# A change to a kernel

A Trainium2 kernel in raw Bass. Each change is traced through the code before it is run; then its result is given, and at the end why.

## The inputs

From the reference program:

~~~python
kernel_name = 'mk_conv_preact_d2_conv_nchw128_fa776f'
_drawn_inputs = setup_inputs
def setup_inputs(seed: int = 0):
    np.random.seed(seed)
    _w = jnp.asarray
    def _rec_inputs():
        import jax
        import jax.numpy as jnp
        _gk = jax.random.key(seed)
        x = -0.0003929 + 0.9999 * jax.random.normal(jax.random.fold_in(_gk, 1), (8, 128, 128, 128), jnp.float32)
        return x
    x = _rec_inputs()
    def _L0_conv_setup():
        import jax, jax.numpy as jnp
        import numpy as np
        HEADS = 4
        DIM_HEAD = 32
        DIM = 128
        HIDDEN = HEADS * DIM_HEAD
        key = jax.random.key(seed)
        k1, k2, k3, k4 = jax.random.split(key, 4)
        B, C, H, W = (8, DIM, 128, 128)
        x = jax.random.normal(k1, (B, C, H, W), dtype=jnp.float32)
        w_qkv = jax.random.normal(k2, (3 * HIDDEN, DIM), dtype=jnp.float32) * (1.0 / np.sqrt(DIM))
        w_out = jax.random.normal(k3, (DIM, HIDDEN), dtype=jnp.float32) * (1.0 / np.sqrt(HIDDEN))
        b_out = jax.random.normal(k4, (DIM,), dtype=jnp.float32) * 0.01
        return {'x': x, 'w_qkv': w_qkv, 'w_out': w_out, 'b_out': b_out}
    _L0_conv_all = _L0_conv_setup()
    _L0_conv_in = {k: v for k, v in _L0_conv_all.items() if k in ('w_qkv', 'w_out', 'b_out', )}
    del _L0_conv_all
    def _L1_conv_setup():
        import jax, jax.numpy as jnp
        import numpy as np
        K = 3
        OUT = 128
        PAD = K // 2
        key = jax.random.key(seed)
        k1, k2 = jax.random.split(key)
        x = jax.random.normal(k1, (32, 128, 56, 56), dtype=jnp.float32)
        weight = jax.random.normal(k2, (K * K * OUT, 128), dtype=jnp.float32) * 0.05
        return {'x': x, 'weight': weight}
    _L1_conv_all = _L1_conv_setup()
    _L1_conv_in = {k: v for k, v in _L1_conv_all.items() if k in ('weight', )}
    del _L1_conv_all
    return {
        "x": x,
        "L0_conv_w_qkv": _L0_conv_in["w_qkv"],
        "L0_conv_w_out": _L0_conv_in["w_out"],
        "L0_conv_b_out": _L0_conv_in["b_out"],
        "L1_conv_weight": _L1_conv_in["weight"],
    }
def setup_inputs(seed=0):
    import zlib
    import numpy as np
    out = dict(_drawn_inputs(seed))
    spreads = {}
    factors = {'L0_conv_b_out': 6.295}
    for name, (base, spread) in spreads.items():
        noise = np.random.default_rng([zlib.crc32(name.encode()), seed]).standard_normal(out[name].shape)
        drawn = base * np.exp(spread * noise) if base else spread * noise
        out[name] = jnp.asarray(drawn.astype(out[name].dtype))
    for name, factor in factors.items():
        out[name] = (out[name] * factor).astype(out[name].dtype)
    return out
~~~

## The kernel

This version passes the check below. Parts that the changes do not touch are left out, as marked.

~~~python
from contextlib import ExitStack
import numpy as np
import concourse.bass as bass
import concourse.mybir as mybir
IMAGES, CH, HEIGHT, WIDTH = 8, 128, 128, 128
PIXELS = HEIGHT * WIDTH
GROUPS = 32
HEADS = 4
KSIZE = 3
EPS = 1e-5
CHUNK = 512
TILES = PIXELS // CHUNK
SUB = CHUNK // 128
LOADS = 8
PER_LOAD = TILES // LOADS
CT = 2 * CHUNK
CTILES = PIXELS // CT
MACROS = CTILES // 2
PAIRS = CT // (2 * WIDTH)
UNITS = 4
M1, M2, M0, M3 = range(UNITS)
PADDED = WIDTH + 2
COLUMNS = (0, 2, 1)
ONES = 1
GRAM = ONES + CH
HUGE = 3.0e38
W_PIECES = [(M1, 0, 1), (M1, 1, 2), (M1, 2, 3), (M2, 0, 2), (M2, 2, 3), (M0, 0, 3), (M3, 0, 3)]
NEXT_UNIT_AT = 3
CHAIN = 4
ATTEND = range(2, 5)
PER_SLOT = 3
FIRST_PROJECTION = 20
PROJECTED = (3, 3, 3, 3, 3, 3, 3, 3, 3, 3, 2)
EARLY = (0, 3, 3, 2, 3, 3, 3, 3, 3, 3)
STATISTICS = (0, 2, 2, 2, 0)
# ... lines 36 to 45 left out
    slot = 4 * macro + tile - FIRST_PROJECTION
# ... lines 47 to 55 left out
def early_statistics(macro, tile):
    slot = 4 * macro + tile - FIRST_PROJECTION
    return range(sum(EARLY[:slot]), sum(EARLY[:slot + 1])) if 0 <= slot < len(EARLY) else ()
def build(nc, x, w_key, w_value, w_query, w_out, b_out, w_top, w_middle, w_bottom, identity, group_mean, head_mask, out):
    f32, f32r = mybir.dt.float32, mybir.dt.float32r
    ALU, ACT = mybir.AluOpType, mybir.ActivationFunctionType
    ctx = ExitStack()
    with ctx:
        def sb(name, shape, dt=f32):
            return ctx.enter_context(nc.sbuf_tensor(name, shape, dt))
        def ps(name, shape):
            return ctx.enter_context(nc.psum_tensor(name, shape, f32))
        def sem(name):
            return ctx.enter_context(nc.semaphore(name))
        x_img = sb("x_img", [CH, PIXELS])
        x1_img = sb("x1_img", [CH, PIXELS])
        t_rows = sb("t_rows", [CH, UNITS, PAIRS, WIDTH])
        win_hi = sb("win_hi", [CH, UNITS, PAIRS, PADDED], f32r)
        win_lo = sb("win_lo", [CH, UNITS, PAIRS, PADDED], f32r)
        wc_raw = sb("wc_raw", [CH, UNITS, KSIZE * CH])
        wc_g1 = sb("wc_g1", [CH, KSIZE * CH])
        wc_mid = sb("wc_mid", [CH, 2, CH])
        wc_hi = sb("wc_hi", [CH, UNITS, KSIZE * CH], f32r)
        wc_lo = sb("wc_lo", [CH, UNITS, KSIZE * CH], f32r)
        m1_sb = sb("m1_sb", [CH, CHUNK])
        out_stage = sb("out_stage", [CH, 2, CT])
        xc = sb("xc", [CH, 2, CHUNK])
        xs_hi = sb("xs_hi", [CH, 2, CHUNK], f32r)
        xs_lo = sb("xs_lo", [CH, 2, CHUNK], f32r)
        e_chunk = sb("e_chunk", [CH, 2, CHUNK])
        et = sb("et", [128, 2, SUB, CH])
        xt = sb("xt", [128, 2, SUB, GRAM])
        gram = sb("gram", [CH, GRAM])
        neg_max = sb("neg_max", [CH, 4])
        alpha = sb("alpha", [CH, 4])
        wk_raw = sb("wk_raw", [CH, CH])
        wv_sb = sb("wv_sb", [CH, CH])
        wq_sb = sb("wq_sb", [CH, CH])
        wo_sb = sb("wo_sb", [CH, CH])
        ident = sb("ident", [CH, CH])
        half_ident = sb("half_ident", [CH, CH])
        gmat = sb("gmat", [CH, CH])
        mask = sb("mask", [CH, CH])
        wk_tmp = sb("wk_tmp", [CH, CH])
        wk_hi = sb("wk_hi", [CH, CH], f32r)
        wk_lo = sb("wk_lo", [CH, CH], f32r)
        chain_sb = sb("chain_sb", [CH, CH])
        a_full = sb("a_full", [CH, CH])
        x_stats = sb("x_stats", [CH, TILES * 6])
        x1_stats = sb("x1_stats", [CH, TILES * 6])
        moments = sb("moments", [CH, 2, 2])
        shift = sb("shift", [CH, 1])
        x1_shift2 = sb("x1_shift2", [CH, 1])
        x1_mean = sb("x1_mean", [CH, 1])
        dev = sb("dev", [CH, 2])
        var_in = sb("var_in", [CH, 2])
        var_eps = sb("var_eps", [CH, 2])
        rstd = sb("rstd", [CH, 2])
        minus_half = sb("minus_half", [CH, 1])
        b_sb = sb("b_sb", [CH, 1])
        x1_bias = sb("x1_bias", [CH, 1])
        out_bias = sb("out_bias", [CH, 1])
        denom_inv = sb("denom_inv", [CH, 1])
        conv_ps = ps("conv_ps", [CH, 2, CHUNK])
        proj_ps = ps("proj_ps", [CH, 2, CHUNK])
        xt_ps = ps("xt_ps", [128, CHUNK])
        et_ps = ps("et_ps", [128, CHUNK])
        gram_ps = ps("gram_ps", [CH, CHUNK])
        small_ps = ps("small_ps", [CH, CHUNK])
        mean_ps, var_ps, mat_ps = small_ps[:, 0:1], small_ps[:, 4:5], small_ps[:, 128:128 + CH]
        weights_loaded = sem("weights_loaded")
        constants_set = sem("constants_set")
        x_loaded = [sem(f"x_loaded{g}") for g in range(LOADS)]
        stage_free = [sem(f"stage_free{s}") for s in range(2)]
        moments_ready = sem("moments_ready")
        mean_done = sem("mean_done")
        shift_ready = sem("shift_ready")
        var_in_ready = sem("var_in_ready")
        var_done = sem("var_done")
        var_eps_ready = sem("var_eps_ready")
        rstd_ready = sem("rstd_ready")
        start_set = sem("start_set")
        wk_ready = sem("wk_ready")
        xc_ready = sem("xc_ready")
        key_hi_ready = sem("key_hi_ready")
        key_lo_ready = sem("key_lo_ready")
        key_done = sem("key_done")
        max_ready = sem("max_ready")
        exp_ready = sem("exp_ready")
        alpha_ready = sem("alpha_ready")
        xt_done = sem("xt_done")
        et_done = sem("et_done")
        xt_ready = sem("xt_ready")
        et_ready = sem("et_ready")
        gram_done = sem("gram_done")
        gram_added = sem("gram_added")
        chain_in = sem("chain_in")
        chain_out = sem("chain_out")
# ... lines 154 to 158 left out
        win_hi_ready = sem("win_hi_ready")
        win_lo_ready = sem("win_lo_ready")
        wc_mid_ready = sem("wc_mid_ready")
        wc_hi_ready = sem("wc_hi_ready")
        wc_lo_ready = sem("wc_lo_ready")
        unit_done = sem("unit_done")
        m1_taken = sem("m1_taken")
        m2_taken = sem("m2_taken")
        y_made = sem("y_made")
        out_bias_ready = sem("out_bias_ready")
        weights_combined = sem("weights_combined")
        dve_settled = sem("dve_settled")
        DVE_STEPS = 7
        def x_chunk(j):
            return x_img[:, bass.ds(j * CHUNK, CHUNK)]
        def x1_chunk(j):
            return x1_img[:, bass.ds(j * CHUNK, CHUNK)]
        def rows(ap):
            return ap.rearrange("c (r w) -> c r w", w=WIDTH)
        def row_pairs(start, pairs=PAIRS):
            return x1_img[:, bass.ds(start, 2 * pairs * WIDTH)].rearrange("c (p two w) -> c two p w", two=2, w=WIDTH)
        def stage_rows(slot, which):
            return out_stage[:, slot, :].rearrange("c (p two w) -> c two p w", two=2, w=WIDTH)[:, which]
        def next_units(i, tile, last_round):
            t = 2 * i + tile // 2
            if tile % 2 == 0:
                return [(t, M0), (t, M3)]
            if last_round and tile == 3:
                return []
            return [(t + 1, M1), (t + 1, M2)]
        def places(work):
            if ("chain", 0) in work:
                return None, (4, 5), 4
            if not work or work[0][0] == "stats":
                return 0, (0, 0), 0
            if ("first", 0) in work:
                return 0, (2, 3), 3
            if ("scale",) in work:
                return 0, (1, 1), 1
            if ("mean",) in work:
                return 0, (1, 2), 2
            return {2: (0, (0, 1), 1), 3: (0, (0, 1), 2), 6: (1, (1, 2), 4)}.get(len(work), (0, (0, 0), 0))
        def known(t, value):
            return isinstance(t, int) and t == value
        def blocks(ap):
            return ap.rearrange("n (s c) -> n s c", c=CH)
        def image_steps(engine, macro_step, transition):
            def step(q, conv, attend):
                def macro(i):
                    macro_step(i, q, conv, attend)
# ... lines 209 to 226 left out
        def work_of(i, tile, attend):
            if not attend:
                return []
            if not isinstance(i, int):
                first = (i - ATTEND.start) * (4 * PER_SLOT)
                return [("attend", first + k, k) for k in range(PER_SLOT * tile, PER_SLOT * (tile + 1))]
            return attention_work(i, tile)
        def more(j, ahead):
            return not isinstance(j, int) or j + ahead < TILES
        block = ctx.enter_context(nc.Block())
        @block.sync
        def _(sp):
            def load(q, g):
                sp.dma_start(x_img[:, g * PER_LOAD * CHUNK:(g + 1) * PER_LOAD * CHUNK],
                             x[q, :, g * PER_LOAD * CHUNK:(g + 1) * PER_LOAD * CHUNK]).then_inc(x_loaded[g], 16)
            def reload(q, g):
                sp.wait_ge(proj_in_ready, TILES * (q - 1) + PER_LOAD * (g + 1))
                load(q, g)
            def store(p, u, slot):
                sp.wait_ge(y_made, 2 * CTILES * p + 2 * u + 2)
                sp.dma_start(out[p, :, bass.ds(u * CT, CT)], out_stage[:, slot, :]).then_inc(stage_free[slot], 16)
            def early_stores(p, count):
                with sp.Fori(0, count // 2) as v:
                    store(p, 2 * v, 0)
                    store(p, 2 * v + 1, 1)
# ... lines 252 to 255 left out
            def late(p, reloading):
                q = p + 2
                for what, n in [("s", 8), ("s", 9), ("r", 0), ("r", 1), ("s", 10), ("r", 2), ("s", 11), ("r", 3),
                                ("r", 4), ("s", 12), ("r", 5), ("s", 13), ("r", 6), ("r", 7), ("s", 14), ("s", 15)]:
                    if what == "s":
                        store(p, n, n % 2)
                    elif reloading:
                        reload(q, n)
# ... lines 264 to 272 left out
        def _(pe):
            def three(ps_out, w_hi, w_lo, m_hi, m_lo, start, stop):
                pe.matmul(ps_out, w_hi, m_hi, start=start, stop=False)
                pe.matmul(ps_out, w_hi, m_lo, start=False, stop=False)
                return pe.matmul(ps_out, w_lo, m_hi, start=False, stop=stop)
            def conv_part(p, i, tile, part, parts):
# ... lines 279 to 281 left out
                for unit, c in entries[len(entries) * part // parts:len(entries) * (part + 1) // parts]:
                    if c == 0:
# ... lines 284 to 286 left out
                        elif unit == M3:
                            pe.wait_ge(m2_taken, CTILES * p + t + 1)
                        elif not known(t, 0):
                            pe.wait_ge(y_made, 2 * (CTILES * p + t - 1) + unit - M1 + 1)
                    if known(t, 0):
                        for n, (piece_unit, c0, _) in enumerate(W_PIECES):
                            if (piece_unit, c0) == (unit, c):
                                pe.wait_ge(wc_lo_ready, len(W_PIECES) * p + n + 1)
                    w = slice(c * CH, (c + 1) * CH)
                    dx = COLUMNS[c]
                    last = three(rows(conv_ps[:, unit % 2, :]), wc_hi[:, unit, w], wc_lo[:, unit, w],
                                 win_hi[:, unit, :, dx:dx + WIDTH], win_lo[:, unit, :, dx:dx + WIDTH],
                                 c == 0, c == KSIZE - 1)
                    if c == KSIZE - 1:
                        last.then_inc(unit_done, 1)
            def key(q, j, slot):
                pe.wait_ge(key_lo_ready, TILES * q + j + 1)
                three(proj_ps[:, slot, :], wk_hi[:, :], wk_lo[:, :], xs_hi[:, slot, :], xs_lo[:, slot, :],
                      True, True).then_inc(key_done, 1)
            def turn_x(q, j, slot):
                pe.wait_ge(xc_ready, TILES * q + j + 1)
                if not (isinstance(j, int) and j == 0):
                    pe.wait_ge(xt_ready, TILES * q + j)
                for s in range(SUB):
                    last = pe.transpose(xt_ps[:, s * 128:(s + 1) * 128], xc[:, slot, s * 128:(s + 1) * 128], ident[:, :])
                last.then_inc(xt_done, 1)
            def turn_e(q, j, slot):
                pe.wait_ge(exp_ready, TILES * q + j + 1)
                if not (isinstance(j, int) and j == 0):
                    pe.wait_ge(et_ready, TILES * q + j)
                for s in range(SUB):
                    last = pe.transpose(et_ps[:, s * 128:(s + 1) * 128], e_chunk[:, slot, s * 128:(s + 1) * 128], ident[:, :])
                last.then_inc(et_done, 1)
            def gram_product(q, j, slot):
                pe.wait_ge(xt_ready, TILES * q + j + 1)
                pe.wait_ge(et_ready, TILES * q + j + 1)
                pe.wait_ge(gram_added, (TILES + 1) * q + j + 1)
                for s in range(SUB):
                    last = pe.matmul(gram_ps[:, 0:GRAM], et[:, slot, s, :], xt[:, slot, s, :],
                                     start=(s == 0), stop=(s == SUB - 1))
                last.then_inc(gram_done, 1)
            def chain(q, n):
                pe.wait_ge(chain_in, CHAIN * q + n + 1)
                if n == 0:
                    last = pe.transpose(mat_ps, gram[:, ONES:ONES + CH], ident[:, :])
                elif n == 1:
                    last = pe.matmul(mat_ps, wv_sb[:, :], chain_sb[:, :], start=True, stop=True)
                elif n == 2:
                    last = pe.matmul(mat_ps, chain_sb[:, :], wo_sb[:, :], start=True, stop=True)
                else:
                    last = pe.matmul(mat_ps, wq_sb[:, :], chain_sb[:, :], start=True, stop=True)
                last.then_inc(chain_out, 1)
            def project(q, j):
                if j == 0:
                    pe.wait_ge(a_ready, q + 1)
                pe.wait_ge(proj_in_ready, TILES * q + j + 1)
                if j >= 2:
                    pe.wait_ge(x1_ready, TILES * q + j - 1)
                pe.matmul(proj_ps[:, j % 2, :], a_full[:, :], xc[:, j % 2, :], start=True, stop=True).then_inc(proj_done, 1)
            def macro_step(i, q, conv, attend):
                for tile in range(4):
# ... lines 348 to 350 left out
                    for part in range(parts):
# ... lines 352 to 362 left out
                        elif w == ("first", 0):
                            pe.wait_ge(wk_ready, q + 1)
                            key(q, 0, 0)
                            turn_x(q, 0, 0)
# ... lines 367 to 378 left out
                        elif w[0] == "mean":
                            pe.wait_ge(moments_ready, 2 * q + norm + 1)
                            pe.matmul(mean_ps, gmat[:, :], moments[:, norm, 0:1], start=True, stop=True).then_inc(mean_done, 1)
                        elif w[0] == "variance":
                            pe.wait_ge(var_in_ready, 2 * q + norm + 1)
                            pe.matmul(var_ps, gmat[:, :], var_in[:, norm:norm + 1], start=True, stop=True).then_inc(var_done, 1)
            pe.wait_ge(weights_loaded, 16 * 11)
            pe.wait_ge(constants_set, 4)
            image_steps(pe, macro_step, lambda q, conv, attend: None)
        @block.scalar
        def _(act):
            for dst, src in ((ident, identity), (gmat, group_mean), (mask, head_mask), (wk_raw, w_key), (wv_sb, w_value),
                             (wq_sb, w_query), (wo_sb, w_out), (b_sb, b_out), (wc_raw[:, M0, :], w_top), (wc_g1, w_middle),
                             (wc_raw[:, M3, :], w_bottom)):
                act.dma_start(dst[:, :], src).then_inc(weights_loaded, 16)
            for slot in range(2):
                act.sem_inc(stage_free[slot], 16)
            def exp_chunk(q, j, k):
                act.wait_ge(max_ready, TILES * q + j + 1)
                act.activation(e_chunk[:, k % 2, :], proj_ps[:, k % 2, :], ACT.Exp, bias=neg_max[:, k % 4:k % 4 + 1],
                               scale=-1.0).then_inc(exp_ready, 1)
                act.activation(alpha[:, k % 4:k % 4 + 1], neg_max[:, (k - 1) % 4:(k - 1) % 4 + 1], ACT.Exp,
                               bias=neg_max[:, k % 4:k % 4 + 1], scale=-1.0).then_inc(alpha_ready, 1)
            def key_hi(q, j, slot):
                act.wait_ge(xc_ready, TILES * q + j + 1)
                if not (isinstance(j, int) and j < 2):
                    act.wait_ge(key_done, TILES * q + j - 1)
                act.activation(xs_hi[:, slot, :], xc[:, slot, :], ACT.Identity).then_inc(key_hi_ready, 1)
            def take_xt(q, j, slot):
                act.wait_ge(xt_done, TILES * q + j + 1)
                act.activation(xt[:, slot, :, ONES:GRAM], blocks(xt_ps[:, :]), ACT.Identity).then_inc(xt_ready, 1)
            def take_et(q, j, slot):
                act.wait_ge(et_done, TILES * q + j + 1)
                act.activation(et[:, slot, :, :], blocks(et_ps[:, :]), ACT.Identity).then_inc(et_ready, 1)
            def proj_in(q, j):
                if j >= 2:
                    act.wait_ge(proj_done, TILES * q + j - 1)
                else:
                    act.wait_ge(key_done, TILES * q + TILES - 1 + j)
                    act.wait_ge(xt_done, TILES * q + TILES - 1 + j)
                act.activation(xc[:, j % 2, :], x_chunk(j), ACT.Identity, bias=shift[:, 0:1]).then_inc(proj_in_ready, 1)
            def take_x1(q, conv, j):
                act.wait_ge(proj_done, TILES * q + j + 1)
                if conv:
                    act.wait_ge(rows_made, UNITS * (CTILES * (q - 1) + min((j + 1) // 2, CTILES - 1) + 1))
                act.activation(x1_chunk(j), proj_ps[:, j % 2, :], ACT.Identity, bias=x1_bias[:, 0:1]).then_inc(x1_ready, 1)
            def window_hi(p, t, unit, fresh=False):
                u = UNITS * (CTILES * p + t) + unit
                act.wait_ge(rows_made, u + 1)
                if not fresh:
                    act.wait_ge(unit_done, u - UNITS + 1)
                act.activation(win_hi[:, unit, :, 1:1 + WIDTH], t_rows[:, unit, :, :], ACT.Identity,
                               bias=x1_shift2[:, 0:1] if unit == M2 else 0.0).then_inc(win_hi_ready, 1)
            def take_m1(p, t):
                act.wait_ge(unit_done, UNITS * (CTILES * p + t) + M1 + 1)
                if not known(t, 0):
                    act.wait_ge(m2_taken, CTILES * p + t)
                act.activation(m1_sb[:, :], conv_ps[:, M1 % 2, :], ACT.Identity).then_inc(m1_taken, 1)
            def macro_step(i, q, conv, attend):
                last_round = isinstance(i, int) and i == MACROS - 1
                for tile in range(4):
                    work = work_of(i, tile, attend)
                    sums_at, windows_at, middle_at = places(work)
                    prepared = next_units(i, tile, last_round) if conv else []
                    for n, w in enumerate(work or [("rest",)]):
                        for (t, unit), at in zip(prepared, windows_at):
                            if n == at and not (known(t, 0) and unit == M0):
                                window_hi(q - 1, t, unit, fresh=known(t, 0))
                        if conv and n == middle_at and tile % 2 == 0:
                            take_m1(q - 1, 2 * i + tile // 2)
                        if w[0] == "attend":
                            j, k = w[1], w[2]
                            if more(j, 1):
                                take_xt(q, j + 1, (k + 1) % 2)
                            if more(j, 3):
                                key_hi(q, j + 3, (k + 3) % 2)
                            if more(j, 1):
                                take_et(q, j + 1, (k + 1) % 2)
                            if more(j, 2):
                                exp_chunk(q, j + 2, k + 2)
                        elif w[0] == "centre":
                            act.wait_ge(shift_ready, 2 * q + 1)
                            act.activation(xc[:, 0, :], x_chunk(0), ACT.Identity, bias=shift[:, 0:1]).then_inc(xc_ready, 1)
                            act.activation(xc[:, 1, :], x_chunk(1), ACT.Identity, bias=shift[:, 0:1]).then_inc(xc_ready, 1)
                        elif w[0] == "scale":
                            key_hi(q, 0, 0)
                            key_hi(q, 1, 1)
                        elif w == ("first", 0):
                            exp_chunk(q, 0, 0)
                            take_xt(q, 0, 0)
                        elif w == ("first", 1):
                            exp_chunk(q, 1, 1)
                            key_hi(q, 2, 0)
                        elif w == ("first", 2):
                            take_et(q, 0, 0)
                        elif w == ("chain", 0):
                            proj_in(q, 0)
                            proj_in(q, 1)
                        elif w[0] == "project":
                            take_x1(q, conv, w[1])
                            if more(w[1], 2):
                                proj_in(q, w[1] + 2)
            def transition(q, conv, attend):
                if attend:
                    window_hi(q, 0, M1, fresh=not conv)
                    act.wait_ge(shift_ready, 2 * q + 2)
                    window_hi(q, 0, M2, fresh=not conv)
                    act.wait_ge(rstd_ready, 2 * q + 2)
                    for n, (unit, c0, c1) in enumerate(W_PIECES):
                        w = slice(c0 * CH, c1 * CH)
                        if n == len(W_PIECES) - 1:
                            window_hi(q, 0, M0, fresh=not conv)
                        if conv:
                            act.wait_ge(unit_done, UNITS * (CTILES * q - 1) + unit + 1)
                        if unit in (M1, M2) and c0 == KSIZE - 1:
                            act.wait_ge(wc_mid_ready, 2 * q + unit - M1 + 1)
                            act.activation(wc_hi[:, unit, w], wc_mid[:, unit, :], ACT.Identity).then_inc(wc_hi_ready, 1)
                        else:
                            act.activation(wc_hi[:, unit, w], wc_raw[:, unit, w], ACT.Identity,
                                           scale=rstd[:, 1:2]).then_inc(wc_hi_ready, 1)
            act.wait_ge(constants_set, 4)
            act.wait_ge(weights_loaded, 16 * 11)
            image_steps(act, macro_step, transition)
        @block.vector
        def _(dve):
            steps = [0]
            def settle(q, instruction):
                steps[0] += 1
                instruction.then_inc(dve_settled, 1)
                dve.wait_ge(dve_settled, DVE_STEPS * q + steps[0])
            def group_norm(q, norm, stage):
                n = 2 * q + norm + 1
                if stage == "gather":
                    if norm == 0:
                        dve.memset(neg_max[:, 3:4], HUGE).then_inc(start_set, 1)
                    else:
                        dve.memset(gram[:, :], 0.0).then_inc(gram_added, 1)
                    dve.bn_aggr(moments[:, norm, :], (x1_stats if norm else x_stats)[:, :]).then_inc(moments_ready, 1)
                elif stage == "mean":
                    dve.wait_ge(mean_done, n)
                    dve.wait_ge(moments_ready, n)
                    if norm == 0:
                        dve.tensor_scalar(shift[:, :], mean_ps, -1.0, None, ALU.mult).then_inc(shift_ready, 1)
                    else:
                        dve.tensor_scalar(x1_shift2[:, :], mean_ps, -2.0, None, ALU.mult)
                        dve.tensor_copy(x1_mean[:, :], mean_ps).then_inc(shift_ready, 1)
                    settle(q, dve.tensor_tensor(dev[:, norm:norm + 1], moments[:, norm, 0:1], mean_ps, ALU.subtract))
                    dve.scalar_tensor_tensor(out=var_in[:, norm:norm + 1], in0=dev[:, norm:norm + 1],
                                             scalar=dev[:, norm:norm + 1], in1=moments[:, norm, 1:2],
                                             op0=ALU.mult, op1=ALU.add).then_inc(var_in_ready, 1)
                else:
                    dve.wait_ge(var_done, n)
                    dve.tensor_scalar(var_eps[:, norm:norm + 1], var_ps, EPS, None, ALU.add).then_inc(var_eps_ready, 1)
            def x_statistics(q, j):
                if j % PER_LOAD == 0:
                    dve.wait_ge(x_loaded[j // PER_LOAD], 16 * (q + 1))
                return dve.bn_stats(x_stats[:, 6 * j:6 * j + 6], x_chunk(j))
            def centre(q, j, slot):
                if not (isinstance(j, int) and j < 2):
                    dve.wait_ge(xt_done, TILES * q + j - 1)
                dve.tensor_scalar(xc[:, slot, :], x_chunk(j), shift[:, 0:1], None, ALU.add).then_inc(xc_ready, 1)
            def running_max(q, j, k):
                dve.wait_ge(key_done, TILES * q + j + 1)
                if not (isinstance(j, int) and j == 0):
                    dve.wait_ge(max_ready, TILES * q + j)
                dve.tensor_scalar(e_chunk[:, k % 2, :], proj_ps[:, k % 2, :], 1.0, neg_max[:, (k - 1) % 4:(k - 1) % 4 + 1],
                                  ALU.mult, ALU.min, accum_out=neg_max[:, k % 4:k % 4 + 1]).then_inc(max_ready, 1)
            def key_lo(q, j, slot):
                dve.wait_ge(key_hi_ready, TILES * q + j + 1)
                dve.tensor_tensor(xs_lo[:, slot, :], xc[:, slot, :], xs_hi[:, slot, :].bitcast(f32),
                                  ALU.subtract).then_inc(key_lo_ready, 1)
            def add_gram(q, j, k):
                dve.wait_ge(gram_done, TILES * q + j + 1)
                dve.wait_ge(alpha_ready, TILES * q + j + 1)
                dve.wait_ge(gram_added, (TILES + 1) * q + j + 1)
                dve.scalar_tensor_tensor(out=gram[:, :], in0=gram[:, :], scalar=alpha[:, k % 4:k % 4 + 1],
                                         in1=gram_ps[:, 0:GRAM], op0=ALU.mult, op1=ALU.add).then_inc(gram_added, 1)
            def window_lo(p, t, unit):
                dve.wait_ge(win_hi_ready, UNITS * (CTILES * p + t) + unit + 1)
                hi = win_hi[:, unit, :, 1:1 + WIDTH].bitcast(f32)
                lo = win_lo[:, unit, :, 1:1 + WIDTH]
                if unit == M2:
                    dve.scalar_tensor_tensor(out=lo, in0=t_rows[:, unit, :, :], scalar=x1_shift2[:, 0:1], in1=hi,
                                             op0=ALU.add, op1=ALU.subtract).then_inc(win_lo_ready, 1)
                else:
                    dve.tensor_tensor(lo, t_rows[:, unit, :, :], hi, ALU.subtract).then_inc(win_lo_ready, 1)
            def take_m2(p, t, slot, i):
                dve.wait_ge(unit_done, UNITS * (CTILES * p + t) + M2 + 1)
                dve.wait_ge(m1_taken, CTILES * p + t + 1)
                dve.wait_ge(stage_free[slot], 16 * (MACROS * p + i + 1))
                dve.tensor_tensor(stage_rows(slot, 0), rows(m1_sb[:, :]), rows(conv_ps[:, M2 % 2, :]), ALU.add)
                dve.tensor_tensor(stage_rows(slot, 1), rows(conv_ps[:, M2 % 2, :]), rows(m1_sb[:, :]),
                                  ALU.subtract).then_inc(m2_taken, 1)
            def finish_rows(p, t, slot, which):
                unit = M3 if which else M0
                dve.wait_ge(unit_done, UNITS * (CTILES * p + t) + unit + 1)
                dve.wait_ge(m2_taken, CTILES * p + t + 1)
                dve.wait_ge(out_bias_ready, p + 1)
                dve.scalar_tensor_tensor(out=stage_rows(slot, which), in0=rows(conv_ps[:, unit % 2, :]),
                                         scalar=out_bias[:, 0:1], in1=stage_rows(slot, which), op0=ALU.add,
                                         op1=ALU.add).then_inc(y_made, 1)
            def prepare_weights():
                dve.wait_ge(weights_loaded, 16 * 11)
                ends = wc_raw[:, M1, :]
                dve.tensor_tensor(ends, wc_raw[:, M0, :], wc_raw[:, M3, :], ALU.add).then_inc(weights_combined, 1)
                dve.wait_ge(weights_combined, 1)
                dve.tensor_tensor(wc_raw[:, M2, :], ends, wc_g1[:, :], ALU.add).then_inc(weights_combined, 1)
                dve.tensor_tensor(ends, ends, wc_g1[:, :], ALU.subtract).then_inc(weights_combined, 1)
                dve.wait_ge(weights_combined, 3)
                dve.tensor_scalar(wc_raw[:, M1:M2 + 1, :], wc_raw[:, M1:M2 + 1, :], 0.5, None,
                                  ALU.mult).then_inc(weights_combined, 1)
                dve.tensor_scalar(half_ident[:, :], ident[:, :], 0.5, None, ALU.mult).then_inc(weights_combined, 1)
                dve.wait_ge(weights_combined, 5)
            def start_attention(q):
                dve.wait_ge(weights_loaded, 16 * 11)
                dve.tensor_tensor(x1_bias[:, :], b_sb[:, :], shift[:, 0:1], ALU.subtract)
                dve.wait_ge(rstd_ready, 2 * q + 1)
                settle(q, dve.tensor_scalar(wk_tmp[:, :], wk_raw[:, :], rstd[:, 0:1], -1.0, ALU.mult, ALU.mult))
                settle(q, dve.tensor_copy(wk_hi[:, :], wk_tmp[:, :]))
                dve.tensor_tensor(wk_lo[:, :], wk_tmp[:, :], wk_hi[:, :].bitcast(f32), ALU.subtract).then_inc(wk_ready, 1)
                key_lo(q, 0, 0)
                key_lo(q, 1, 1)
            def chain(q, n, beside):
                if n == 0:
                    dve.wait_ge(gram_added, (TILES + 1) * (q + 1))
                    settle(q, dve.reciprocal(denom_inv[:, :], gram[:, 0:1]))
                    dve.tensor_scalar(gram[:, ONES:ONES + CH], gram[:, ONES:ONES + CH], denom_inv[:, 0:1], None,
                                      ALU.mult).then_inc(chain_in, 1)
                    beside()
                    dve.wait_ge(chain_out, CHAIN * q + 1)
                    dve.tensor_scalar(chain_sb[:, :], mat_ps, rstd[:, 0:1], None, ALU.mult).then_inc(chain_in, 1)
                elif n == 1:
                    dve.wait_ge(chain_out, CHAIN * q + 2)
                    dve.tensor_tensor(chain_sb[:, :], mat_ps, mask[:, :], ALU.mult).then_inc(chain_in, 1)
                elif n == 2:
                    dve.wait_ge(chain_out, CHAIN * q + 3)
                    dve.tensor_copy(chain_sb[:, :], mat_ps).then_inc(chain_in, 1)
                else:
                    dve.wait_ge(chain_out, CHAIN * q + 4)
                    dve.scalar_tensor_tensor(out=a_full[:, :], in0=mat_ps, scalar=rstd[:, 0:1], in1=ident[:, :],
                                             op0=ALU.mult, op1=ALU.add).then_inc(a_ready, 1)
            def macro_step(i, q, conv, attend):
                if known(i, 0):
# ... lines 622 to 624 left out
                for tile in range(4):
# ... lines 626 to 632 left out
                    def sums():
                        if conv and tile % 2 == 1:
                            take_m2(q - 1, t, slot, i)
                        elif conv and not known(t, 0):
                            finish_rows(q - 1, t - 1, 1 - slot, 1)
                    def convolution_part(n):
                        if n == sums_at:
                            sums()
                        for (ahead, unit), at in zip(prepared, windows_at):
                            if n == at and not (known(ahead, 0) and unit == M0):
                                window_lo(q - 1, ahead, unit)
                        if conv and n == middle_at and tile % 2 == 1:
                            finish_rows(q - 1, t, slot, 0)
                    for n, w in enumerate(work or [("rest",)]):
                        if w[0] != "attend":
                            convolution_part(n)
                        if w[0] == "stats":
                            j = w[1]
                            ins = x_statistics(q, j)
                            if j == TILES - 1:
                                settle(q, ins)
                        elif w[0] in ("gather", "mean", "variance"):
                            if last_round and w[0] == "variance":
                                window_lo(q, 0, M1)
                            group_norm(q, norm, w[0])
                        elif w[0] == "scale":
                            start_attention(q)
                        elif w == ("first", 0):
                            dve.wait_ge(start_set, q + 1)
                            running_max(q, 0, 0)
                            centre(q, 2, 0)
                        elif w == ("first", 1):
                            running_max(q, 1, 1)
                            key_lo(q, 2, 0)
                        elif w[0] == "attend":
                            j, k = w[1], w[2]
                            if more(j, 3):
                                centre(q, j + 3, (k + 3) % 2)
                            if more(j, 2):
                                running_max(q, j + 2, k + 2)
                            if more(j, 3):
                                key_lo(q, j + 3, (k + 3) % 2)
                            convolution_part(n)
                            add_gram(q, j, k)
                        elif w[0] == "chain":
                            if w[1] == 0 and not conv:
                                prepare_weights()
                            chain(q, w[1], sums)
                        elif w[0] == "project":
                            j = w[1]
                            dve.wait_ge(x1_ready, TILES * q + j + 1)
                            ins = dve.bn_stats(x1_stats[:, 6 * j:6 * j + 6], x1_chunk(j))
                            if j == TILES - 1:
                                settle(q, ins)
                                group_norm(q, 1, "gather")
                    if attend and isinstance(i, int) and not known(q, IMAGES - 1):
                        for j in early_statistics(i, tile):
                            x_statistics(q + 1, j)
            def transition(q, conv, attend):
                if attend:
                    dve.wait_ge(rstd_ready, 2 * q + 2)
                    for n, (unit, c0, c1) in enumerate(W_PIECES):
                        w = slice(c0 * CH, c1 * CH)
                        if n == 1:
                            centre_column = slice((KSIZE - 1) * CH, KSIZE * CH)
                            dve.scalar_tensor_tensor(out=wc_mid[:, M1, :], in0=wc_raw[:, M1, centre_column],
                                                     scalar=rstd[:, 1:2], in1=half_ident[:, :], op0=ALU.mult,
                                                     op1=ALU.subtract).then_inc(wc_mid_ready, 1)
                            dve.scalar_tensor_tensor(out=wc_mid[:, M2, :], in0=wc_raw[:, M2, centre_column],
                                                     scalar=rstd[:, 1:2], in1=half_ident[:, :], op0=ALU.mult,
# ... lines 703 to 710 left out
                        if c1 == KSIZE and unit in (M1, M2):
                            dve.wait_ge(wc_mid_ready, 2 * q + unit - M1 + 1)
                            dve.tensor_tensor(wc_lo[:, unit, w], wc_mid[:, unit, :], wc_hi[:, unit, w].bitcast(f32),
                                              ALU.subtract).then_inc(wc_lo_ready, 1)
                        else:
                            dve.scalar_tensor_tensor(out=wc_lo[:, unit, w], in0=wc_raw[:, unit, w], scalar=rstd[:, 1:2],
                                                     in1=wc_hi[:, unit, w].bitcast(f32), op0=ALU.mult,
                                                     op1=ALU.subtract).then_inc(wc_lo_ready, 1)
                    if conv:
                        dve.wait_ge(y_made, 2 * CTILES * q)
# ... lines 721 to 728 left out
        def _(pool):
# ... lines 730 to 734 left out
            def rstd_of(q, norm):
                pool.wait_ge(var_eps_ready, 2 * q + norm + 1)
                pool.tensor_tensor(rstd[:, norm:norm + 1], var_eps[:, norm:norm + 1], minus_half[:, :],
                                   ALU.pow).then_inc(rstd_ready, 1)
            def make_rows(p, t, unit, fresh=False):
# ... lines 740 to 743 left out
                if unit == M1:
                    pool.tensor_tensor(dst, here[:, 1], here[:, 0], ALU.subtract).then_inc(rows_made, 1)
                elif unit == M2:
                    pool.tensor_tensor(dst, here[:, 0], here[:, 1], ALU.add).then_inc(rows_made, 1)
                elif unit == M0 and known(t, 0):
                    pool.tensor_scalar(dst[:, 0, :], here[:, 1, 0], -1.0, x1_mean[:, 0:1], ALU.mult, ALU.add)
                    pool.tensor_tensor(dst[:, 1:, :], row_pairs(WIDTH, PAIRS - 1)[:, 0], here[:, 1, 1:],
                                       ALU.subtract).then_inc(rows_made, 1)
                elif unit == M0:
                    pool.tensor_tensor(dst, row_pairs(t * CT - WIDTH)[:, 0], here[:, 1], ALU.subtract).then_inc(rows_made, 1)
                elif known(t, CTILES - 1):
                    pool.tensor_scalar(dst[:, PAIRS - 1, :], here[:, 0, PAIRS - 1], -1.0, x1_mean[:, 0:1], ALU.mult, ALU.add)
                    pool.tensor_tensor(dst[:, 0:PAIRS - 1, :], here[:, 0, 1:], here[:, 0, 0:PAIRS - 1],
                                       ALU.subtract).then_inc(rows_made, 1)
                else:
                    pool.tensor_tensor(dst, row_pairs(t * CT + 2 * WIDTH)[:, 0], here[:, 0],
                                       ALU.subtract).then_inc(rows_made, 1)
            def macro_step(i, q, conv, attend):
                for tile in range(4):
                    if conv:
                        for t, unit in next_units(i, tile, known(i, MACROS - 1)):
                            if not (known(t, 0) and unit == M0):
                                make_rows(q - 1, t, unit, fresh=known(t, 0))
                    for w in work_of(i, tile, attend):
                        if w[0] == "variance" and i < MACROS - 1:
                            rstd_of(q, 0)
            def transition(q, conv, attend):
                if attend:
                    pool.wait_ge(x1_ready, TILES * q + CT // CHUNK)
                    make_rows(q, 0, M1, fresh=not conv)
                    make_rows(q, 0, M2, fresh=not conv)
                    rstd_of(q, 1)
                    make_rows(q, 0, M0, fresh=True)
            image_steps(pool, macro_step, transition)
_ORDER = ["x", "w_key", "w_value", "w_query", "w_out", "b_out", "w_top", "w_middle", "w_bottom", "identity", "group_mean", "head_mask"]
def kernel(x, L0_conv_w_qkv, L0_conv_w_out, L0_conv_b_out, L1_conv_weight):
# ... lines 780 to 800 left out
    args = [nc.dram_tensor(f"in_{n}", arrays[n].shape, mybir.dt.float32, kind="ExternalInput").ap() for n in _ORDER]
    args.append(nc.dram_tensor("out", (IMAGES, CH, PIXELS), mybir.dt.float32, kind="ExternalOutput").ap())
# ... lines 803 to 806 left out
~~~

## The check

Each version is built for the chip and then run in the instruction-level simulator with its race detector on. The run must end, and the outputs must be finite and agree with the reference within bounds. A version can fail by a data race, a semaphore race, a deadlock, NaN or inf, wrong values, a read of memory that it has not written, or a refusal by the build. The simulator fills memory that was never written with NaN and refuses most reads of bytes that still belong to an earlier tile.

## Change 1, to the kernel above

~~~diff
--- before.py
+++ after.py
@@ -80,8 +80,6 @@
         m1_sb = sb("m1_sb", [CH, CHUNK])
         out_stage = sb("out_stage", [CH, 2, CT])
         xc = sb("xc", [CH, 2, CHUNK])
-        xs_hi = sb("xs_hi", [CH, 2, CHUNK], f32r)
-        xs_lo = sb("xs_lo", [CH, 2, CHUNK], f32r)
         e_chunk = sb("e_chunk", [CH, 2, CHUNK])
         et = sb("et", [128, 2, SUB, CH])
         xt = sb("xt", [128, 2, SUB, GRAM])
@@ -96,9 +94,7 @@
         half_ident = sb("half_ident", [CH, CH])
         gmat = sb("gmat", [CH, CH])
         mask = sb("mask", [CH, CH])
-        wk_tmp = sb("wk_tmp", [CH, CH])
-        wk_hi = sb("wk_hi", [CH, CH], f32r)
-        wk_lo = sb("wk_lo", [CH, CH], f32r)
+        wk_now = sb("wk_now", [CH, CH])
         chain_sb = sb("chain_sb", [CH, CH])
         a_full = sb("a_full", [CH, CH])
         x_stats = sb("x_stats", [CH, TILES * 6])
@@ -137,8 +133,7 @@
         start_set = sem("start_set")
         wk_ready = sem("wk_ready")
         xc_ready = sem("xc_ready")
-        key_hi_ready = sem("key_hi_ready")
-        key_lo_ready = sem("key_lo_ready")
+        first_xc_ready = sem("first_xc_ready")
         key_done = sem("key_done")
         max_ready = sem("max_ready")
         exp_ready = sem("exp_ready")
@@ -168,7 +163,7 @@
         out_bias_ready = sem("out_bias_ready")
         weights_combined = sem("weights_combined")
         dve_settled = sem("dve_settled")
-        DVE_STEPS = 7
+        DVE_STEPS = 5
         def x_chunk(j):
             return x_img[:, bass.ds(j * CHUNK, CHUNK)]
         def x1_chunk(j):
@@ -299,12 +294,16 @@
                                  c == 0, c == KSIZE - 1)
                     if c == KSIZE - 1:
                         last.then_inc(unit_done, 1)
+            def wait_for_centred(q, j):
+                if isinstance(j, int) and j < 2:
+                    pe.wait_ge(first_xc_ready, 2 * q + j + 1)
+                else:
+                    pe.wait_ge(xc_ready, (TILES - 2) * q + j - 1)
             def key(q, j, slot):
-                pe.wait_ge(key_lo_ready, TILES * q + j + 1)
-                three(proj_ps[:, slot, :], wk_hi[:, :], wk_lo[:, :], xs_hi[:, slot, :], xs_lo[:, slot, :],
-                      True, True).then_inc(key_done, 1)
+                wait_for_centred(q, j)
+                pe.matmul(proj_ps[:, slot, :], wk_now[:, :], xc[:, slot, :], start=True, stop=True).then_inc(key_done, 1)
             def turn_x(q, j, slot):
-                pe.wait_ge(xc_ready, TILES * q + j + 1)
+                wait_for_centred(q, j)
                 if not (isinstance(j, int) and j == 0):
                     pe.wait_ge(xt_ready, TILES * q + j)
                 for s in range(SUB):
@@ -399,11 +398,6 @@
                                scale=-1.0).then_inc(exp_ready, 1)
                 act.activation(alpha[:, k % 4:k % 4 + 1], neg_max[:, (k - 1) % 4:(k - 1) % 4 + 1], ACT.Exp,
                                bias=neg_max[:, k % 4:k % 4 + 1], scale=-1.0).then_inc(alpha_ready, 1)
-            def key_hi(q, j, slot):
-                act.wait_ge(xc_ready, TILES * q + j + 1)
-                if not (isinstance(j, int) and j < 2):
-                    act.wait_ge(key_done, TILES * q + j - 1)
-                act.activation(xs_hi[:, slot, :], xc[:, slot, :], ACT.Identity).then_inc(key_hi_ready, 1)
             def take_xt(q, j, slot):
                 act.wait_ge(xt_done, TILES * q + j + 1)
                 act.activation(xt[:, slot, :, ONES:GRAM], blocks(xt_ps[:, :]), ACT.Identity).then_inc(xt_ready, 1)
@@ -450,25 +444,19 @@
                             j, k = w[1], w[2]
                             if more(j, 1):
                                 take_xt(q, j + 1, (k + 1) % 2)
-                            if more(j, 3):
-                                key_hi(q, j + 3, (k + 3) % 2)
                             if more(j, 1):
                                 take_et(q, j + 1, (k + 1) % 2)
                             if more(j, 2):
                                 exp_chunk(q, j + 2, k + 2)
                         elif w[0] == "centre":
                             act.wait_ge(shift_ready, 2 * q + 1)
-                            act.activation(xc[:, 0, :], x_chunk(0), ACT.Identity, bias=shift[:, 0:1]).then_inc(xc_ready, 1)
-                            act.activation(xc[:, 1, :], x_chunk(1), ACT.Identity, bias=shift[:, 0:1]).then_inc(xc_ready, 1)
-                        elif w[0] == "scale":
-                            key_hi(q, 0, 0)
-                            key_hi(q, 1, 1)
+                            act.activation(xc[:, 0, :], x_chunk(0), ACT.Identity, bias=shift[:, 0:1]).then_inc(first_xc_ready, 1)
+                            act.activation(xc[:, 1, :], x_chunk(1), ACT.Identity, bias=shift[:, 0:1]).then_inc(first_xc_ready, 1)
                         elif w == ("first", 0):
                             exp_chunk(q, 0, 0)
                             take_xt(q, 0, 0)
                         elif w == ("first", 1):
                             exp_chunk(q, 1, 1)
-                            key_hi(q, 2, 0)
                         elif w == ("first", 2):
                             take_et(q, 0, 0)
                         elif w == ("chain", 0):
@@ -536,6 +524,7 @@
             def centre(q, j, slot):
                 if not (isinstance(j, int) and j < 2):
                     dve.wait_ge(xt_done, TILES * q + j - 1)
+                    dve.wait_ge(key_done, TILES * q + j - 1)
                 dve.tensor_scalar(xc[:, slot, :], x_chunk(j), shift[:, 0:1], None, ALU.add).then_inc(xc_ready, 1)
             def running_max(q, j, k):
                 dve.wait_ge(key_done, TILES * q + j + 1)
@@ -543,10 +532,6 @@
                     dve.wait_ge(max_ready, TILES * q + j)
                 dve.tensor_scalar(e_chunk[:, k % 2, :], proj_ps[:, k % 2, :], 1.0, neg_max[:, (k - 1) % 4:(k - 1) % 4 + 1],
                                   ALU.mult, ALU.min, accum_out=neg_max[:, k % 4:k % 4 + 1]).then_inc(max_ready, 1)
-            def key_lo(q, j, slot):
-                dve.wait_ge(key_hi_ready, TILES * q + j + 1)
-                dve.tensor_tensor(xs_lo[:, slot, :], xc[:, slot, :], xs_hi[:, slot, :].bitcast(f32),
-                                  ALU.subtract).then_inc(key_lo_ready, 1)
             def add_gram(q, j, k):
                 dve.wait_ge(gram_done, TILES * q + j + 1)
                 dve.wait_ge(alpha_ready, TILES * q + j + 1)
@@ -593,11 +578,7 @@
                 dve.wait_ge(weights_loaded, 16 * 11)
                 dve.tensor_tensor(x1_bias[:, :], b_sb[:, :], shift[:, 0:1], ALU.subtract)
                 dve.wait_ge(rstd_ready, 2 * q + 1)
-                settle(q, dve.tensor_scalar(wk_tmp[:, :], wk_raw[:, :], rstd[:, 0:1], -1.0, ALU.mult, ALU.mult))
-                settle(q, dve.tensor_copy(wk_hi[:, :], wk_tmp[:, :]))
-                dve.tensor_tensor(wk_lo[:, :], wk_tmp[:, :], wk_hi[:, :].bitcast(f32), ALU.subtract).then_inc(wk_ready, 1)
-                key_lo(q, 0, 0)
-                key_lo(q, 1, 1)
+                dve.tensor_scalar(wk_now[:, :], wk_raw[:, :], rstd[:, 0:1], -1.0, ALU.mult, ALU.mult).then_inc(wk_ready, 1)
             def chain(q, n, beside):
                 if n == 0:
                     dve.wait_ge(gram_added, (TILES + 1) * (q + 1))
@@ -663,15 +644,12 @@
                             centre(q, 2, 0)
                         elif w == ("first", 1):
                             running_max(q, 1, 1)
-                            key_lo(q, 2, 0)
                         elif w[0] == "attend":
                             j, k = w[1], w[2]
                             if more(j, 3):
                                 centre(q, j + 3, (k + 3) % 2)
                             if more(j, 2):
                                 running_max(q, j + 2, k + 2)
-                            if more(j, 3):
-                                key_lo(q, j + 3, (k + 3) % 2)
                             convolution_part(n)
                             add_gram(q, j, k)
                         elif w[0] == "chain":
~~~

### Trace

1. Hunks in order.
- `xs_hi`, `xs_lo`, `wk_tmp`, `wk_hi`, `wk_lo` leave SBUF; `wk_now` [128,128] f32 enters.
- `key_hi_ready` and `key_lo_ready` go; `first_xc_ready` enters. `DVE_STEPS` goes from 7 to 5.
- PE: new `wait_for_centred`; `key` becomes one f32 matmul of `wk_now` and `xc` into `proj_ps[:, slot]`; `turn_x` uses the new wait.
- ACT: `key_hi` and its calls go; "centre" increments `first_xc_ready`.
- DVE: `centre` gains a `key_done` wait; `key_lo` and its calls go; `start_attention` writes `wk_now` and increments `wk_ready`.

2. `DVE_STEPS`. Settles left per image: the last `x_statistics` (1), `group_norm` "mean" for two norms (2), `chain` n=0 (1), the last projected chunk (1). The sum is 5. The old code had two more in `start_attention`, making 7. The base `DVE_STEPS * q` therefore still matches.

3. New semaphore counts. ACT increments `first_xc_ready` twice per image, so chunks 0 and 1 wait for 2q+1 and 2q+2. DVE increments `xc_ready` for chunks 2 to 31, 30 per image; chunk j is increment 30q+j-1. For q=0, j=2 waits for 1; j=17 for 16; j=31 for 30. For q=1, j=2 waits for 31. Each semaphore now has one incrementing engine, so ACT and DVE cannot satisfy each other's waits.

4. Does a symbolic index take the wrong branch? In the loop of `work_of`, j can be an expression whose value is 0. A `turn_x` for chunk 1 reached through such an index would take the else branch and wait for 30q+0, which says nothing about chunk 1. ACT wrote chunk 1 before `first_xc_ready` reached 2q+2. `running_max(q, 1, 1)` belongs to ("first", 1) and needs `key_done` 32q+2, so PE's key of chunk 1 comes earlier in the schedule. With an integer index it waits for 2q+2, and PE processes its queue in order. The exact PE call is in a left-out line, but the weak wait is harmless if that call is the integer one.

5. Operands of the new matmul. `wk_now` and `xc` are both f32 in SBUF, and the output is 512 fp32 columns, one bank. `start=True, stop=True` makes it a complete group. `project` has the same operand classes with `a_full`. `wk_now` is -rstd times `wk_raw`, the same value and sign as `wk_tmp`, so the product is still minus the keys and `scale=-1.0` still fits. Dropping the hi/lo split loses no term.

6. `wk_now` lifetime. DVE writes it after `rstd_ready` 2q+1, and PE waits for `wk_ready` q+1 before `key(q, 0, 0)`. For the overwrite in the next image, DVE's `running_max` of chunk 31 has already waited for `key_done` 32(q+1), so all old reads are finished. Ordered.

7. Overwrites of `xc`. Key now reads `xc` itself. `centre(j)` rewrites the slot of chunk j-2; it waits for `xt_done` 32q+j-1 and, newly, `key_done` 32q+j-1, so both readers of chunk j-2 are done. At j=2 this means key 0, which `running_max(q, 0, 0)` awaited just before; no cycle forms. At j=31 it means key 29. `proj_in` 0 and 1 wait for `key_done` and `xt_done` at 32q+31 and 32q+32, covering chunks 30 and 31. The next image's ACT "centre" follows ACT's `take_x1` of chunk 31, which waited for `proj_done`. All close.

8. Overwrites of `proj_ps`. The removed `key_lo_ready` wait also certified that the bank's earlier readers were done. Is `running_max(j-2)` done before `key(j)`? In trip t DVE runs `centre(t+3)` after `running_max(t+1)` of the trip before, and the Trainium skill gives VectorE a strict FIFO queue, with a held next op; the increment of `centre(j)` follows. At the image start, ACT's `first_xc_ready` follows `take_x1(31)`, so the projections have been read.

9. Is `exp_chunk(j-2)` done before `key(j)`? Formerly `key_hi(j)` on ACT came after it. Now `centre(j)` does not wait for ACT's exp of j-2: `add_gram(j-4)`, the last one before it, waits for `alpha` of j-4, and `turn_x(j-2)` waits for `take_xt(j-3)`, which precedes `exp_chunk(j-2)` on ACT. A remaining cover is PE order: `turn_e(j-2)` waits for `exp_ready` 32q+j-1, so if PE issues it before `key(j)`, the bank is free. Those lines of PE's `macro_step` are left out.

10. Printed evidence for that order. `running_max(j)` overwrites the `e_chunk` slot that `turn_e(j-2)` reads. Its direct wait is `key_done` 32q+j+1, and the preceding `add_gram(j-3)` waits for `gram_done` of j-3. The passing code therefore has `turn_e(j-2)` before `key(j)` or before the gram product of j-3 on PE. The first closes step 9 fully; the second alone would not. Nothing printed shows a key ahead of that turn.

11. Other hand-overs. `neg_max` slot reuse needs alpha of j-3, which `add_gram(j-3)` awaited before `running_max(j)`. The `alpha` slot is safe because ACT's `exp_chunk` follows that `running_max`. `xt` and `et` reuse goes through the unchanged `xt_done` and `et_done`. `x1_bias` is read far later, after DVE's `a_ready`. "scale" now matches no ACT branch and does nothing there.

12. Forecast. Counts, lifetimes and operands hold. The riskiest new access is key's write of `proj_ps` against ACT's exp read two chunks earlier; it is closed by `pe.wait_ge(exp_ready, TILES * q + j + 1)` in `turn_e`, provided the unseen PE order puts that first. A data race on that bank is the residual risk; a pass is expected.

Verdict before the run: it passes the check (chance of passing: 77 in 100).

### Result

The version passed the check. It also gave the right result on a Trainium2 chip.

## Why change 1 passed

A near version failed with a semaphore race:

~~~text
SemaphoreRace: DVE (I-6341) increments semaphore 121:xc_ready from 2 to 3 and is not ordered after PE (I-385)'s wait for it >= 2, which can be met by Activation (I-4205) (incremented it to 2) and also by this update: on hardware the wait may pass after either.
~~~

From that version to this one:

~~~diff
--- before.py
+++ after.py
@@ -134,4 +134,5 @@
         wk_ready = sem("wk_ready")
         xc_ready = sem("xc_ready")
+        first_xc_ready = sem("first_xc_ready")
         key_done = sem("key_done")
         max_ready = sem("max_ready")
@@ -294,9 +295,14 @@
                     if c == KSIZE - 1:
                         last.then_inc(unit_done, 1)
+            def wait_for_centred(q, j):
+                if isinstance(j, int) and j < 2:
+                    pe.wait_ge(first_xc_ready, 2 * q + j + 1)
+                else:
+                    pe.wait_ge(xc_ready, (TILES - 2) * q + j - 1)
             def key(q, j, slot):
-                pe.wait_ge(xc_ready, TILES * q + j + 1)
+                wait_for_centred(q, j)
                 pe.matmul(proj_ps[:, slot, :], wk_now[:, :], xc[:, slot, :], start=True, stop=True).then_inc(key_done, 1)
             def turn_x(q, j, slot):
-                pe.wait_ge(xc_ready, TILES * q + j + 1)
+                wait_for_centred(q, j)
                 if not (isinstance(j, int) and j == 0):
                     pe.wait_ge(xt_ready, TILES * q + j)
@@ -445,6 +451,6 @@
                         elif w[0] == "centre":
                             act.wait_ge(shift_ready, 2 * q + 1)
-                            act.activation(xc[:, 0, :], x_chunk(0), ACT.Identity, bias=shift[:, 0:1]).then_inc(xc_ready, 1)
-                            act.activation(xc[:, 1, :], x_chunk(1), ACT.Identity, bias=shift[:, 0:1]).then_inc(xc_ready, 1)
+                            act.activation(xc[:, 0, :], x_chunk(0), ACT.Identity, bias=shift[:, 0:1]).then_inc(first_xc_ready, 1)
+                            act.activation(xc[:, 1, :], x_chunk(1), ACT.Identity, bias=shift[:, 0:1]).then_inc(first_xc_ready, 1)
                         elif w == ("first", 0):
                             exp_chunk(q, 0, 0)
~~~

The easiest place to break was the count that PE waits on before reading `xc`. Two engines fill that buffer: ACT writes chunks 0 and 1 in "centre", DVE writes chunks 2 to 31 in `centre`.

In the near version both engines incremented `xc_ready`. The message gives the rule: PE's wait for at least 2 can be met by Activation's increment to 2 and also by DVE's increment from 2 to 3, which nothing orders after that wait or after Activation's increment to 2. The value waited for matches chunk 1 of the first image, by `TILES * q + j + 1`.

Here ACT increments `first_xc_ready`, and PE waits for it with `pe.wait_ge(first_xc_ready, 2 * q + j + 1)`. DVE alone increments `xc_ready`, 30 times per image, so `pe.wait_ge(xc_ready, (TILES - 2) * q + j - 1)` means 1 for chunk 2 and 30 for chunk 31 of image 0, and 31 for chunk 2 of image 1.

The other new access is PE's key matmul reading `xc` itself. `dve.wait_ge(key_done, TILES * q + j - 1)` holds DVE's rewrite of the slot until the key of chunk j-2 is done. Removing that line was not run.

The trace in hindsight. The forecast was right. Step 3 decided it: one incrementing engine per semaphore, with counts 1, 16, 30 and 31 that recount correctly. Step 7 closes the rewrites of `xc`; step 2's five settles also recount.

Two steps claim too much, without changing the verdict. Step 10's "therefore" does not follow chunk by chunk: for j from 2 to 30, `centre(j+1)` runs before `running_max(j)` on DVE and waits for `xt_done` of `turn_x(j-1)`, so `turn_e(j-2)` standing before that turn on PE would also order those overwrites, and for these chunks the either-or is not complete. Step 8's "held next op" does not apply here: the Trainium skill holds an op when start quadrants change, and these operands all start at partition 0; the in-order queue is what the step can lean on. Steps 4, 9 and 10 rested on PE's left-out `macro_step` lines: the call for chunk 1, and `turn_e(j-2)` standing before `key(j)`. The pass settles both doubts for the simulated program: no race was reported on `proj_ps`, and no early read of chunk 1. The right result on the chip agrees, although one correct run does not prove an ordering.

To carry over. When a change removes waits and lets another engine wait directly on a semaphore that two engines increment, check whether a later increment by the second engine can meet the same wait while ordered neither after that wait nor after the increments it counts; if the semaphore is split, recount each wait's value per image.
